# A change to a kernel

A Trainium2 kernel in raw Bass. Each change is traced through the code before it is run; then its result is given, and at the end why.

## The inputs

From the reference program:

~~~python
kernel_name = 'mk_lm_tower_d1_tok_ids768_r4_317f6e'
~~~

The reference program's inputs, by name, type and shape:

~~~text
x: int32 [16, 128]
mask_BS_i1_0: int32 [16, 128]
L0_tok_tok_table: float32 [30522, 192]
L0_tok_seg_table: float32 [2, 192]
L0_tok_pos_table: float32 [128, 192]
L0_tok_gamma: float32 [192]
L0_tok_beta: float32 [192]
L0_attn_qA: float32 [192, 48]
L0_attn_qB: float32 [48, 192]
L0_attn_kA: float32 [192, 48]
L0_attn_kB: float32 [48, 192]
L0_attn_vA: float32 [192, 48]
L0_attn_vB: float32 [48, 192]
L0_attn_o_w: float32 [192, 192]
L0_ffn_w_fc: float32 [768, 192]
L0_ffn_b_fc: float32 [768]
L0_ffn_w_proj: float32 [192, 768]
L0_ffn_b_proj: float32 [192]
L0_ffn_alpha_e: float32 [3]
L0_ffn_alpha_r: float32 [3]
~~~

## The kernel

This version passes the check below.

~~~python
import concourse.bass as bass
from concourse import mybir
from contextlib import ExitStack
B, T, D = 16, 128, 192
HEADS, HD = 6, 32
RANK = 48
HID = 768
KH = D // 2
KC = 2 * D // 128
PARTS = [(k, 128, "hi") for k in range(KC)] + [(0, 128, "lo"), (1, D - 128, "lo")]
HPB = HEADS // 2
PB = 512
VW = HD + 1
GROUP = 4
NG = B // GROUP
GT = GROUP * T
HC = HID // 128
EPS = 1e-5
MASKED = -1e30
SCALE = float(HD) ** -0.5
EMBEDS, RATIOS = (96, 144, 192), (2, 3, 4)
NC9 = len(EMBEDS) * len(RATIOS)
LAG_S, LAG_PV, LAG_OW, LAG_X2 = 1, 2, 3, 4
LEAD_EMB, LEAD_ST0, LEAD_LN0, LEAD_LN1 = 4, 3, 2, 1
FIRST, LAST = -LEAD_EMB, B - 1 + LAG_X2
N0 = 2 * KC
NCOEF = N0 + HC + 1
AHEAD = 4
EARLY = 0
EARLY_COEFS = 8
COEF_STEPS = {-1: range(8, 10), 0: range(10, 12), 1: range(12, NCOEF)}
SPLIT_STEPS = {0: range(0, 2), 1: range(2, 4), 2: range(4, N0), 3: range(N0, N0 + 2),
               B - LEAD_EMB: range(N0 + 2, N0 + 4), B - LEAD_EMB + 1: range(N0 + 4, NCOEF)}
STEADY = (LAG_X2 + 1, B - LEAD_EMB)
DRAIN = B + LAG_S
HID_PE = {"inside": {DRAIN - 1: range(0, 1), DRAIN: range(2, 3)},
          "behind": {DRAIN - 1: range(1, 2), DRAIN + 1: range(3, HC)}}
HID_ACT = {DRAIN: range(0, 1), DRAIN + 1: range(1, 3), DRAIN + 2: range(3, HC)}
HID_DVE = {DRAIN + 1: range(0, 1), DRAIN + 2: range(1, HC)}
def lm_layer(nc, ids_seg, tok_table, rows_in, pos_rope, qkv_low_rank, o_w, w_fc, b_fc, w_proj, mixing, out):
    fp32, bf16, f32r = mybir.dt.float32, mybir.dt.bfloat16, mybir.dt.float32r
    ALU, ACT, AX = mybir.AluOpType, mybir.ActivationFunctionType, mybir.AxisListType
    ctx = ExitStack()
    with ctx:
        def sb(name, shape, dt=fp32):
            return ctx.enter_context(nc.sbuf_tensor(name, shape, dt))
        def sem(name):
            return ctx.enter_context(nc.semaphore(name))
        ids_seg_sb = sb("ids_seg_sb", [T, 2 * B], mybir.dt.int32)
        ids_sb, seg_i = ids_seg_sb[:, 0:B], ids_seg_sb[:, B:2 * B]
        seg_f = sb("seg_f", [T, B])
        rows_sb = sb("rows_sb", [T, 5 * D])
        seg_rows, gamma_sb, beta_sb = rows_sb[:, 0:2 * D], rows_sb[:, 2 * D:3 * D], rows_sb[:, 3 * D:4 * D]
        bproj_sb = rows_sb[:, 4 * D:5 * D]
        seg_diff = sb("seg_diff", [T, D])
        pos_rope_sb = sb("pos_rope_sb", [T, D + 4 * HD])
        pos_sb, cos_sb = pos_rope_sb[:, 0:D], pos_rope_sb[:, D:D + 2 * HD]
        sin_sb = pos_rope_sb[:, D + 2 * HD:D + 4 * HD]
        proj_sb = sb("proj_sb", [RANK, 3 * 2 * D + 3 * D])
        projA, projB = proj_sb[:, 0:3 * 2 * D], proj_sb[:, 3 * 2 * D:3 * 3 * D]
        wqkv = {"hi": sb("wqkv_hi", [128, KC * 3 * D], f32r), "lo": sb("wqkv_lo", [128, 2 * 3 * D], f32r)}
        wo_sb = sb("wo_sb", [KH, 2 * D])
        w0 = sb("w0", [128, KC * HID])
        w0_part = {"hi": sb("w0_hi", [128, KC * HID], f32r), "lo": sb("w0_lo", [128, 2 * HID], f32r)}
        w1 = sb("w1", [128, HC * D])
        w1_parts = sb("w1_parts", [128, HC * 2 * D], f32r)
        bfc_sb = sb("bfc_sb", [128, HC])
        b0 = sb("b0", [128, HC])
        b1 = sb("b1", [T, D])
        mixing_sb = sb("mixing_sb", [NC9, 2 * D + HID + 2])
        m_in_sb, m_out_sb = mixing_sb[:, 0:2 * D], mixing_sb[:, 2 * D:2 * D + HID]
        alphas = mixing_sb[:, 2 * D + HID:]
        mix = sb("mix", [NC9, 2 * D + 2])
        mix_part = {"hi": sb("mix_hi", [NC9, 2 * D + 2], f32r), "lo": sb("mix_lo", [NC9, 2 * D + 2], f32r)}
        m_out_r = sb("m_out_r", [NC9, HID], f32r)
        ones9 = sb("ones9", [NC9, T])
        ones_r = sb("ones_r", [NC9, T], f32r)
        coef0 = sb("coef0", [128, KC * HID])
        coef1 = sb("coef1", [128, HC * (D + 1)])
        coef_b = sb("coef_b", [T, D])
        ident = sb("ident", [128, 128])
        ident_b = sb("ident_b", [128, 128], bf16)
        causal = sb("causal", [128, T], bf16)
        half_neg = sb("half_neg", [T, 1])
        eps_sb = sb("eps_sb", [T, 1])
        H = sb("H", [T, B * D])
        seg_add = sb("seg_add", [T, D])
        emb_sum = sb("emb_sum", [T, D])
        bn = [sb(f"bn{k}", [T, 6]) for k in range(3)]
        mv = [sb(f"mv{k}", [T, 2]) for k in range(3)]
        ve = [sb(f"ve{k}", [T, 1]) for k in range(3)]
        rstd = [sb(f"rstd{k}", [T, 1]) for k in range(3)]
        x1 = sb("x1", [T, D])
        x1_parts = sb("x1_parts", [T, 2 * D])
        x1T = sb("x1T", [128, KC * T], f32r)
        cos_part = sb("cos_part", [T, 2 * D])
        sin_part = sb("sin_part", [T, 2 * D])
        qk = sb("qk", [T, 2 * D])
        qkT = sb("qkT", [KH, 4 * T])
        vaug = sb("vaug", [T, B * HEADS * VW])
        nmax = sb("nmax", [T, HEADS])
        p = sb("p", [T, HEADS * T])
        pT = sb("pT", [T, HEADS * T])
        rsum = sb("rsum", [T, HEADS])
        o = sb("o", [T, D])
        oT = sb("oT", [KH, 2 * T])
        x2 = sb("x2", [T, D])
        x2_parts = sb("x2_parts", [T, 2 * D])
        x2T = sb("x2T", [128, KC * B * T], f32r)
        h_act = [sb(f"h_act{k}", [128, GT]) for k in range(3)]
        hT = {"hi": sb("hT_hi", [128, HC * GT], f32r), "lo": sb("hT_lo", [128, HC * GT], f32r)}
        def pb(name, banks=1):
            return ctx.enter_context(nc.psum_tensor(name, [128, banks * PB], fp32))
        ps_qk, ps_v, ps_pv, ps_ow, ps_x = (pb(f"ps_{n}")[:, :] for n in ("qk", "v", "pv", "ow", "x"))
        ps_s = pb("ps_s", HPB)
        s_bank = [ps_s[:, j * PB:(j + 1) * PB] for j in range(HPB)]
        s_all = ps_s[:, :].rearrange("p (j n) -> p j n", j=HPB)[:, :, 0:2 * T]
        ps_w = [ps_qk, ps_v, *s_bank, ps_pv]
        ps_c = [ps_ow, ps_x]
        ps_h = [ps_x, ps_qk, ps_v]
        ps_y = [*s_bank, ps_pv]
        ids_in = sem("ids_in")
        emb_in = sem("emb_in")
        attn_in = sem("attn_in")
        mixing_in = sem("mixing_in")
        ffn_in = sem("ffn_in")
        tok_in = [sem(f"tok_in{b}") for b in range(B)]
        tok_rows = sem("tok_rows")
        pool_c = sem("pool_c")
        consts_done = sem("consts_done")
        seg_done = sem("seg_done")
        wqkv_ps = sem("wqkv_ps")
        wqkv_hi = sem("wqkv_hi")
        wqkv_lo = sem("wqkv_lo")
        w_hi = sem("w_hi")
        w_lo = sem("w_lo")
        mix_done = sem("mix_done")
        mix_hi = sem("mix_hi")
        mix_lo = sem("mix_lo")
        coef_ps = sem("coef_ps")
        coef_done = sem("coef_done")
        mixed = sem("mixed")
        emb_done = sem("emb_done")
        stats = [sem(f"stats{k}") for k in range(3)]
        rstd_done = [sem(f"rstd_done{k}") for k in range(3)]
        ve_done = [sem(f"ve_done{k}") for k in range(3)]
        bn_done = [sem(f"bn_done{k}") for k in range(3)]
        seg_added = sem("seg_added")
        emb_summed = sem("emb_summed")
        scaled = sem("scaled")
        h1_done = sem("h1_done")
        rope_parts = sem("rope_parts")
        rsum_done = sem("rsum_done")
        norm0_done = sem("norm0_done")
        h0_done = sem("h0_done")
        x1_norm = sem("x1_norm")
        x1_hi = sem("x1_hi")
        x1_done = sem("x1_done")
        x1T_ps = sem("x1T_ps")
        x1T_done = sem("x1T_done")
        qk_ps = sem("qk_ps")
        v_ps = sem("v_ps")
        v_done = sem("v_done")
        qk_done = sem("qk_done")
        qkT_ps = sem("qkT_ps")
        qkT_done = sem("qkT_done")
        s_ps = sem("s_ps")
        max_done = sem("max_done")
        p_done = sem("p_done")
        pT_ps = sem("pT_ps")
        pT_done = sem("pT_done")
        pv_ps = sem("pv_ps")
        o_done = sem("o_done")
        oT_ps = sem("oT_ps")
        oT_done = sem("oT_done")
        ow_ps = sem("ow_ps")
        x2_norm = sem("x2_norm")
        x2_hi = sem("x2_hi")
        x2_done = sem("x2_done")
        x2T_ps = sem("x2T_ps")
        x2T_done = sem("x2T_done")
        res_done = sem("res_done")
        h_ps = sem("h_ps")
        h_done = sem("h_done")
        h_hi = sem("h_hi")
        h_split = sem("h_split")
        h_used = sem("h_used")
        row_ps = sem("row_ps")
        half_added = sem("half_added")
        y_done = sem("y_done")
        stored = sem("stored")
        block = ctx.enter_context(nc.Block())
        def row(t, b):
            return t[:, bass.ts(b, D)]
        def pipeline(eng, step, after=None):
            for t in range(FIRST, STEADY[0]):
                step(t)
                if after:
                    after(t)
            with eng.Fori(STEADY[0], STEADY[1]) as t:
                step(t)
            for t in range(STEADY[1], LAST + 1):
                step(t)
                if after:
                    after(t)
        def wait_apart(eng, sem, count):
            if not isinstance(count, int):
                eng.wait_ge(sem, 1)
            eng.wait_ge(sem, count)
        def is_row(t, d):
            return not isinstance(t, int) or 0 <= t - d < B
        def later(t, d=0):
            return not isinstance(t, int) or t - d >= 1
        def early(t):
            return isinstance(t, int) and t < EARLY
        def embed(eng, b):
            eng.tensor_tensor(seg_add[:, :], seg_diff[:, :],
                              seg_f[:, bass.ds(b, 1)].to_broadcast([T, D]), ALU.mult).then_inc(seg_added, 1)
            wait_apart(eng, seg_added, b + 1)
            eng.tensor_tensor(emb_sum[:, :], seg_add[:, :], pos_sb, ALU.add).then_inc(emb_summed, 1)
            wait_apart(eng, emb_summed, b + 1)
            eng.wait_ge(tok_rows, b + 1)
            eng.tensor_tensor(row(H, b), row(H, b), emb_sum[:, :], ALU.add).then_inc(emb_done, 1)
        def scale_shift(eng, b):
            wait_apart(eng, norm0_done, b + 1)
            eng.tensor_tensor(row(H, b), row(H, b), gamma_sb, ALU.mult).then_inc(scaled, 1)
            wait_apart(eng, scaled, b + 1)
            eng.tensor_tensor(row(H, b), row(H, b), beta_sb, ALU.add).then_inc(h0_done, 1)
        def chunk0(k, half):
            return slice(k * HID + half * HID // 2, k * HID + (half + 1) * HID // 2)
        @block.sync
        def _(sp):
            sp.dma_start(ids_seg_sb[:, :], ids_seg).then_inc(ids_in, 16)
            sp.dma_start(rows_sb[:, :], rows_in.partition_broadcast(T)).then_inc(emb_in, 16)
            sp.dma_start(mixing_sb[:, :], mixing).then_inc(mixing_in, 16)
            for b in range(B):
                sp.wait_ge(tok_in[b], 16)
                sp.sem_inc(tok_rows, 1)
                if b == AHEAD - 1:
                    sp.dma_start(w0[:, :].rearrange("p (k n) -> p k n", k=KC),
                                 w_fc.rearrange("(k p) n -> p k n", p=128)).then_inc(ffn_in, 16)
                    sp.dma_start(w1[:, :].rearrange("p (c n) -> p c n", c=HC),
                                 w_proj.rearrange("(c p) n -> p c n", p=128)).then_inc(ffn_in, 16)
                    sp.dma_start(bfc_sb[:, :], b_fc).then_inc(ffn_in, 16)
            with sp.Fori(0, NG - 1) as g:
                sp.wait_ge(y_done, g * GROUP + GROUP)
                sp.dma_start(out[bass.ts(g, GROUP), :, :].rearrange("b t d -> t b d"),
                             H[:, bass.ts(g, GROUP * D)].rearrange("t (b d) -> t b d", d=D))\
                  .then_inc(stored, 16)
            for b in range(B - GROUP, B):
                sp.wait_ge(y_done, b + 1)
                sp.dma_start(out[b, :, :], row(H, b)).then_inc(stored, 16)
            sp.wait_ge(stored, 16 * (NG - 1 + GROUP))
        @block.gpsimd
        def _(pool):
            pool.wait_ge(ids_in, 16)
            def gather(b):
                pool.indirect_dma_start(out=row(H, b), out_offset=None, in_=tok_table,
                                        in_offset=bass.IndirectOffsetOnAxis(ap=ids_sb[:, b:b + 1], axis=0))\
                    .then_inc(tok_in[b], 16)
            for b in range(AHEAD):
                gather(b)
            pool.memset(ident[:, :], 0.0).then_inc(pool_c, 1)
            pool.memset(ident_b[:, :], 0.0).then_inc(pool_c, 1)
            pool.memset(causal[:, :], 0.0).then_inc(pool_c, 1)
            pool.memset(vaug[:, :].rearrange("p (n e) -> p n e", e=VW)[:, :, HD:VW], 1.0).then_inc(pool_c, 1)
            pool.memset(half_neg[:, :], -0.5).then_inc(pool_c, 1)
            pool.memset(eps_sb[:, :], EPS).then_inc(pool_c, 1)
            pool.memset(ones9[:, :], 1.0).then_inc(pool_c, 1)
            pool.wait_ge(pool_c, 7)
            for m in (ident, ident_b):
                pool.affine_select(out=m[:, :], in_=m[:, :], compare_op=ALU.not_equal, fill=1.0, base=0,
                                   pattern=[[-1, 128]], channel_multiplier=1).then_inc(consts_done, 1)
            pool.affine_select(out=causal[:, :], in_=causal[:, :], compare_op=ALU.is_ge, fill=MASKED, base=0,
                               pattern=[[-1, T]], channel_multiplier=1).then_inc(consts_done, 1)
            def inv_std(k, b):
                wait_apart(pool, stats[k], b + 1)
                pool.tensor_tensor(ve[k][:, :], mv[k][:, 1:2], eps_sb[:, :], ALU.add).then_inc(ve_done[k], 1)
                pool.wait_ge(ve_done[k], b + 1)
                pool.tensor_tensor(rstd[k][:, :], ve[k][:, :], half_neg[:, :], ALU.pow)\
                    .then_inc(rstd_done[k], 1)
            def step(t):
                if is_row(t, -LEAD_LN0) and not early(t):
                    scale_shift(pool, t + LEAD_LN0)
                if is_row(t, -LEAD_ST0):
                    inv_std(0, t + LEAD_ST0)
                if is_row(t, -LEAD_EMB) and not early(t):
                    if isinstance(t, int) and t == EARLY:
                        pool.wait_ge(emb_done, t + LEAD_EMB)
                    embed(pool, t + LEAD_EMB)
                if is_row(t, LAG_OW):
                    inv_std(2, t - LAG_OW)
                if is_row(t, -LEAD_LN0):
                    inv_std(1, t + LEAD_LN0)
            def between(t):
                begin = AHEAD + (t - FIRST if t < 0 else -FIRST + 2 * t)
                for b in range(begin, min(begin + (1 if t < 0 else 2), B)):
                    gather(b)
                for n in SPLIT_STEPS.get(t, ()):
                    if n < N0 + HC:
                        pool.wait_ge(w_hi, n + 1)
                    if n < 4:
                        w, rows = chunk0(n // 2, n % 2), 128 if n < 2 else D - 128
                        pool.tensor_tensor(w0_part["lo"][0:rows, w], w0[0:rows, w],
                                           w0_part["hi"][0:rows, w].bitcast(fp32), ALU.subtract).then_inc(w_lo, 1)
                    elif N0 <= n < N0 + HC:
                        m = n - N0
                        pool.tensor_tensor(w1_parts[:, (2 * m + 1) * D:(2 * m + 2) * D], w1[:, m * D:(m + 1) * D],
                                           w1_parts[:, 2 * m * D:(2 * m + 1) * D].bitcast(fp32), ALU.subtract)\
                            .then_inc(w_lo, 1)
            pipeline(pool, step, between)
            pool.wait_ge(mixed, NCOEF)
            with pool.Fori(0, NG) as g:
                wait_apart(pool, x2_done, g * GROUP + GROUP)
                rows = H[:, bass.ts(g, GROUP * D)].rearrange("t (b d) -> t b d", d=D)
                pool.tensor_tensor(rows, rows, b1[:, :].unsqueeze(1).to_broadcast([T, GROUP, D]), ALU.add)\
                    .then_inc(res_done, 1)
        @block.scalar
        def _(act):
            act.dma_start(pos_rope_sb[:, :], pos_rope).then_inc(emb_in, 16)
            act.dma_start(proj_sb[:, :], qkv_low_rank).then_inc(attn_in, 16)
            act.dma_start(wo_sb[:, :].rearrange("p (c n) -> p c n", c=2),
                          o_w.rearrange("(c p) n -> p c n", p=KH)).then_inc(attn_in, 16)
            act.wait_ge(mix_done, 2)
            act.copy(mix_part["hi"][:, :], mix[:, :]).then_inc(mix_hi, 1)
            act.copy(m_out_r[:, :], m_out_sb).then_inc(mix_hi, 1)
            act.wait_ge(pool_c, 7)
            act.copy(ones_r[:, :], ones9[:, :]).then_inc(mix_hi, 1)
            for n in range(2 * KC):
                w = slice(n // 2 * 3 * D + n % 2 * 2 * D, n // 2 * 3 * D + (2 + n % 2) * D)
                act.wait_ge(wqkv_ps, n + 1)
                act.copy(wqkv["hi"][:, w], ps_w[n][:, 0:(2 - n % 2) * D]).then_inc(wqkv_hi, 1)
            def coefficients_out(n):
                act.wait_ge(coef_ps, n + 1)
                if n < N0:
                    dst, w = coef0[:, chunk0(n // 2, n % 2)], HID // 2
                elif n < N0 + HC:
                    dst, w = coef1[:, (n - N0) * (D + 1):(n - N0 + 1) * (D + 1)], D + 1
                else:
                    dst, w = coef_b[:, :], D
                act.copy(dst, ps_c[n % 2][:, 0:w]).then_inc(coef_done, 1)
            for n in range(EARLY_COEFS):
                coefficients_out(n)
            def high_part(dst, x):
                return act.copy(dst[:, 0:D].bitcast(f32r), x[:, :])
            def exponentials(slots):
                for h in slots:
                    e = act.activation(p[:, h * T:(h + 1) * T], s_bank[h // 2][:, (h % 2) * T:(h % 2 + 1) * T],
                                       ACT.Exp, bias=nmax[:, h:h + 1])
                return e
            def step(t):
                if is_row(t, LAG_X2):
                    b = t - LAG_X2
                    act.wait_ge(x2_norm, b + 1)
                    if later(t, LAG_X2):
                        act.wait_ge(x2T_ps, b)
                    high_part(x2_parts, x2).then_inc(x2_hi, 1)
                if is_row(t, -LEAD_LN1):
                    b = t + LEAD_LN1
                    act.wait_ge(x1_norm, b + 1)
                    if later(t, -LEAD_LN1):
                        act.wait_ge(x1T_ps, b)
                    high_part(x1_parts, x1).then_inc(x1_hi, 1)
                if isinstance(t, int):
                    for n in COEF_STEPS.get(t - 1, ()):
                        coefficients_out(n)
                if is_row(t, 0):
                    b = t
                    act.wait_ge(v_ps, b + 1)
                    act.copy(vaug[:, bass.ts(b, HEADS * VW)].rearrange("p (h e) -> p h e", e=VW)[:, :, 0:HD],
                             ps_v[:, 0:D].rearrange("p (h e) -> p h e", e=HD)).then_inc(v_done, 1)
                if is_row(t, LAG_S):
                    b = t - LAG_S
                    act.wait_ge(max_done, b + 1)
                    if later(t, LAG_S):
                        act.wait_ge(pT_ps, b)
                    exponentials(range(0, 4)).then_inc(p_done, 1)
                if is_row(t, LAG_S):
                    exponentials(range(4, HEADS)).then_inc(p_done, 1)
                if is_row(t, -LEAD_LN1):
                    b = t + LEAD_LN1
                    act.wait_ge(x1T_ps, b + 1)
                    if later(t, -LEAD_LN1):
                        act.wait_ge(qk_ps, b)
                    act.copy(x1T[:, :], ps_v[:, 0:KC * T]).then_inc(x1T_done, 1)
                if is_row(t, 0):
                    b = t
                    act.wait_ge(qkT_ps, b + 1)
                    if later(t):
                        act.wait_ge(s_ps, b)
                    act.copy(qkT[:, :], ps_qk[0:KH, 0:4 * T]).then_inc(qkT_done, 1)
                if is_row(t, LAG_S):
                    b = t - LAG_S
                    act.wait_ge(pT_ps, b + 1)
                    if later(t, LAG_S):
                        act.wait_ge(pv_ps, b)
                    act.copy(pT[:, :].rearrange("p (j n) -> p j n", j=HPB), s_all).then_inc(pT_done, 1)
                if is_row(t, LAG_PV):
                    b = t - LAG_PV
                    act.wait_ge(oT_ps, b + 1)
                    if later(t, LAG_PV):
                        act.wait_ge(ow_ps, b)
                    act.copy(oT[:, :], ps_pv[0:KH, 0:2 * T]).then_inc(oT_done, 1)
                if is_row(t, LAG_X2):
                    b = t - LAG_X2
                    act.wait_ge(x2T_ps, b + 1)
                    act.copy(x2T[:, :].rearrange("p (k n) -> p k n", k=KC)[:, :, bass.ts(b, T)],
                             ps_ow[:, 0:KC * T].rearrange("p (k n) -> p k n", k=KC)).then_inc(x2T_done, 1)
            def gelu(g, m):
                act.wait_ge(h_ps, g * HC + m + 1)
                if m >= 3 or later(g, 0):
                    act.wait_ge(h_split, g * HC + m - 2)
                act.activation(h_act[m % 3][:, :], ps_h[m % 3][:, :], ACT.Gelu_apprx_tanh,
                               bias=b0[:, m:m + 1]).then_inc(h_done, 1)
            def between(t):
                for n in SPLIT_STEPS.get(t, ()):
                    act.wait_ge(mixed, n + 1)
                    if n < N0:
                        w = chunk0(n // 2, n % 2)
                        act.copy(w0_part["hi"][:, w], w0[:, w]).then_inc(w_hi, 1)
                    elif n < N0 + HC:
                        m = n - N0
                        act.copy(w1_parts[:, 2 * m * D:(2 * m + 1) * D], w1[:, m * D:(m + 1) * D])\
                           .then_inc(w_hi, 1)
                for m in HID_ACT.get(t, ()):
                    gelu(0, m)
            pipeline(act, step, between)
            with act.Fori(1, NG) as g:
                for m in range(HC):
                    gelu(g, m)
        @block.vector
        def _(dve):
            dve.wait_ge(ids_in, 16)
            dve.wait_ge(emb_in, 2 * 16)
            dve.tensor_copy(seg_f[:, :], seg_i).then_inc(seg_done, 1)
            dve.tensor_tensor(pos_sb, pos_sb, seg_rows[:, 0:D], ALU.add).then_inc(seg_done, 1)
            dve.tensor_tensor(seg_diff[:, :], seg_rows[:, D:2 * D], seg_rows[:, 0:D], ALU.subtract)\
               .then_inc(seg_done, 1)
            dve.wait_ge(mixing_in, 16)
            dve.tensor_scalar(mix[:, 0:2 * D], m_in_sb, alphas[:, 0:1], alphas[:, 1:2],
                              ALU.mult, ALU.mult).then_inc(mix_done, 1)
            dve.tensor_tensor(mix[:, 2 * D:2 * D + 2], alphas[:, 0:1].to_broadcast([NC9, 2]),
                              alphas[:, 1:2].to_broadcast([NC9, 2]), ALU.mult).then_inc(mix_done, 1)
            dve.wait_ge(seg_done, 3)
            def layer_stats(k, b, x):
                dve.bn_stats(bn[k][:, :], x).then_inc(bn_done[k], 1)
                wait_apart(dve, bn_done[k], b + 1)
                dve.bn_aggr(mv[k][:, :], bn[k][:, :]).then_inc(stats[k], 1)
            def normalize(k, b, dst, x, done):
                dve.wait_ge(rstd_done[k], b + 1)
                dve.tensor_scalar(dst, x, mv[k][:, 0:1], rstd[k][:, 0:1], ALU.subtract, ALU.mult)\
                   .then_inc(done, 1)
            def low_part(dst, x, hi, b):
                dve.wait_ge(hi, b + 1)
                return dve.tensor_tensor(dst[:, D:2 * D].bitcast(f32r), x[:, :], dst[:, 0:D], ALU.subtract)
            def step(t):
                if is_row(t, -LEAD_LN0):
                    b = t + LEAD_LN0
                    normalize(0, b, row(H, b), row(H, b), norm0_done)
                    if early(t):
                        scale_shift(dve, b)
                if is_row(t, LAG_X2):
                    b = t - LAG_X2
                    normalize(2, b, x2[:, :], row(H, b), x2_norm)
                if is_row(t, -LEAD_LN1):
                    b = t + LEAD_LN1
                    normalize(1, b, x1[:, :], row(H, b), x1_norm)
                if is_row(t, -LEAD_EMB) and early(t):
                    embed(dve, t + LEAD_EMB)
                if is_row(t, -LEAD_ST0):
                    b = t + LEAD_ST0
                    wait_apart(dve, emb_done, b + 1)
                    if later(t, -LEAD_ST0):
                        dve.wait_ge(norm0_done, b)
                    layer_stats(0, b, row(H, b))
                if is_row(t, LAG_X2):
                    b = t - LAG_X2
                    low_part(x2_parts, x2, x2_hi, b).then_inc(x2_done, 1)
                if is_row(t, -LEAD_LN1):
                    b = t + LEAD_LN1
                    low_part(x1_parts, x1, x1_hi, b).then_inc(x1_done, 1)
                if is_row(t, 0):
                    b = t
                    half = HD // 2
                    def heads(x):
                        return x[:, 0:2 * D].rearrange("p (w h e) -> p w h e", w=2, e=HD)
                    def table(x, part):
                        t3 = x.rearrange("p (w e) -> p w e", w=2)[:, :, part]
                        return t3.unsqueeze(2).to_broadcast([T, 2, HEADS, part.stop - part.start])
                    first, second, whole = slice(0, half), slice(half, HD), slice(0, HD)
                    dve.wait_ge(qk_ps, b + 1)
                    if later(t, 0):
                        dve.wait_ge(qk_done, b)
                    dve.tensor_tensor(heads(cos_part), heads(ps_qk), table(cos_sb, whole), ALU.mult)\
                       .then_inc(rope_parts, 1)
                    dve.tensor_tensor(heads(sin_part)[:, :, :, first], heads(ps_qk)[:, :, :, second],
                                      table(sin_sb, first), ALU.mult).then_inc(rope_parts, 1)
                    dve.tensor_tensor(heads(sin_part)[:, :, :, second], heads(ps_qk)[:, :, :, first],
                                      table(sin_sb, second), ALU.mult).then_inc(rope_parts, 1)
                    dve.wait_ge(rope_parts, 3 * b + 3)
                    if later(t, 0):
                        dve.wait_ge(qkT_ps, b)
                    dve.tensor_tensor(qk[:, :], cos_part[:, :], sin_part[:, :], ALU.add).then_inc(qk_done, 1)
                if is_row(t, LAG_S):
                    b = t - LAG_S
                    dve.wait_ge(s_ps, b + 1)
                    if later(t, LAG_S):
                        dve.wait_ge(p_done, 2 * b)
                    dve.tensor_reduce(nmax[:, :].rearrange("p (j c) -> p j c", c=2),
                                      s_all.rearrange("p j (c k) -> p j c k", k=T), AX.X, ALU.max,
                                      negate=True).then_inc(max_done, 1)
                if is_row(t, LAG_PV):
                    b = t - LAG_PV
                    pv3 = ps_pv[:, 0:HEADS * VW].rearrange("p (h e) -> p h e", e=VW)
                    dve.wait_ge(pv_ps, b + 1)
                    dve.reciprocal(rsum[:, :].unsqueeze(2), pv3[:, :, HD:VW]).then_inc(rsum_done, 1)
                    dve.wait_ge(rsum_done, b + 1)
                    if later(t, LAG_PV):
                        dve.wait_ge(oT_ps, b)
                    dve.tensor_tensor(o[:, :].rearrange("p (h e) -> p h e", e=HD), pv3[:, :, 0:HD],
                                      rsum[:, :].unsqueeze(2).to_broadcast([T, HEADS, HD]), ALU.mult)\
                       .then_inc(o_done, 1)
                if is_row(t, LAG_OW):
                    b = t - LAG_OW
                    dve.wait_ge(ow_ps, b + 1)
                    dve.tensor_tensor(row(H, b), row(H, b), ps_ow[:, 0:D], ALU.add).then_inc(h1_done, 1)
                    wait_apart(dve, h1_done, b + 1)
                    if later(t, LAG_OW):
                        dve.wait_ge(x2_norm, b)
                    layer_stats(2, b, row(H, b))
                if is_row(t, -LEAD_LN0):
                    b = t + LEAD_LN0
                    wait_apart(dve, h0_done, b + 1)
                    if later(t, -LEAD_LN0):
                        dve.wait_ge(x1_norm, b)
                    layer_stats(1, b, row(H, b))
            def mix_weights(n):
                dve.wait_ge(ffn_in, 3 * 16)
                dve.wait_ge(coef_done, n + 1)
                if n < N0:
                    w = chunk0(n // 2, n % 2)
                    dve.tensor_tensor(w0[:, w], w0[:, w], coef0[:, w], ALU.mult).then_inc(mixed, 1)
                elif n < N0 + HC:
                    m = n - N0
                    w, c = slice(m * D, (m + 1) * D), m * (D + 1)
                    dve.tensor_tensor(b0[:, m:m + 1], bfc_sb[:, m:m + 1], coef1[:, c + D:c + D + 1], ALU.mult)
                    dve.tensor_tensor(w1[:, w], w1[:, w], coef1[:, c:c + D], ALU.mult).then_inc(mixed, 1)
                else:
                    dve.tensor_tensor(b1[:, :], bproj_sb, coef_b[:, :], ALU.mult).then_inc(mixed, 1)
            def split_hidden(g, m):
                w, x = slice(m * GT, (m + 1) * GT), h_act[m % 3][:, :]
                dve.wait_ge(h_done, g * HC + m + 1)
                if later(g, 0):
                    dve.wait_ge(h_used, (g - 1) * HC + m + 1)
                dve.tensor_copy(hT["hi"][:, w], x).then_inc(h_hi, 1)
                dve.wait_ge(h_hi, g * HC + m + 1)
                dve.tensor_tensor(hT["lo"][:, w], x, hT["hi"][:, w].bitcast(fp32), ALU.subtract)\
                   .then_inc(h_split, 1)
            def fold_low_parts():
                dve.wait_ge(mix_hi, 3)
                dve.tensor_tensor(mix_part["lo"][:, :], mix[:, :], mix_part["hi"][:, :].bitcast(fp32),
                                  ALU.subtract).then_inc(mix_lo, 1)
                for n in range(4):
                    rows = slice(0, 128 if n < 2 else D - 128)
                    w = slice(n // 2 * 3 * D + n % 2 * 2 * D, n // 2 * 3 * D + (2 + n % 2) * D)
                    dve.wait_ge(wqkv_hi, n + 1)
                    dve.tensor_tensor(wqkv["lo"][rows, w], ps_w[n][rows, 0:(2 - n % 2) * D],
                                      wqkv["hi"][rows, w].bitcast(fp32), ALU.subtract).then_inc(wqkv_lo, 1)
            def between(t):
                if t == -3:
                    fold_low_parts()
                for n in SPLIT_STEPS.get(t, ()):
                    mix_weights(n)
                for m in HID_DVE.get(t, ()):
                    split_hidden(0, m)
            pipeline(dve, step, between)
            def residual(g, r):
                x = row(H, g * GROUP + r)
                dve.tensor_tensor(x, x, ps_y[r][:, 0:D], ALU.add).then_inc(half_added, 1)
                dve.wait_ge(half_added, g * GROUP + r + 1)
                dve.tensor_tensor(x, x, ps_y[r][:, D:2 * D], ALU.add).then_inc(y_done, 1)
            with dve.Fori(0, NG - 1) as g:
                for m in range(HC - 1):
                    split_hidden(g + 1, m)
                dve.wait_ge(h_used, g * HC + HC)
                dve.wait_ge(res_done, g + 1)
                for r in range(GROUP):
                    residual(g, r)
                split_hidden(g + 1, HC - 1)
            dve.wait_ge(res_done, NG)
            for r in range(GROUP):
                dve.wait_ge(row_ps, r + 1)
                residual(NG - 1, r)
        @block.tensor
        def _(pe):
            pe.wait_ge(attn_in, 2 * 16)
            for n in range(2 * KC):
                k = n // 2
                for i, j in enumerate((0, 1) if n % 2 == 0 else (2,)):
                    mm = pe.matmul(ps_w[n][:, i * D:(i + 1) * D],
                                   projA[:, j * 2 * D + k * 128:j * 2 * D + (k + 1) * 128],
                                   projB[:, j * D:(j + 1) * D], start=True, stop=True)
                mm.then_inc(wqkv_ps, 1)
            def coefficients(n):
                if n >= 2:
                    pe.wait_ge(coef_done, n - 1)
                dst = ps_c[n % 2]
                for i, part in enumerate(("hi", "lo")):
                    x, ends = mix_part[part], dict(start=(i == 0), stop=(i == 1))
                    if n < N0:
                        k, half = n // 2, n % 2
                        mm = pe.matmul(dst[:, 0:HID // 2], x[:, k * 128:(k + 1) * 128],
                                       m_out_r[:, half * HID // 2:(half + 1) * HID // 2], **ends)
                    elif n < N0 + HC:
                        m = n - N0
                        mm = pe.matmul(dst[:, 0:D + 2], m_out_r[:, m * 128:(m + 1) * 128],
                                       x[:, D:2 * D + 2], **ends)
                    else:
                        mm = pe.matmul(dst[:, 0:D], ones_r[:, :], x[:, 0:D], **ends)
                mm.then_inc(coef_ps, 1)
            pe.wait_ge(mix_hi, 3)
            pe.wait_ge(mix_lo, 1)
            pe.wait_ge(consts_done, 3)
            for n in range(EARLY_COEFS):
                coefficients(n)
            pe.wait_ge(wqkv_hi, 2 * KC)
            pe.wait_ge(wqkv_lo, 4)
            def split_matmul(dst, lhsT, rhs):
                for i, (k, rows, part) in enumerate(PARTS):
                    mm = pe.matmul(dst, lhsT(k, rows, part), rhs(k, rows, part), start=(i == 0),
                                   stop=(i == len(PARTS) - 1))
                return mm
            def hidden(g, m, n):
                if not isinstance(n, int) or n >= 3:
                    pe.wait_ge(h_done, n - 2)
                split_matmul(ps_h[m % 3][:, :],
                             lambda k, rows, part: w0_part[part][0:rows, k * HID + m * 128:k * HID + (m + 1) * 128],
                             lambda k, rows, part: x2T[0:rows, bass.ds(g * GT + k * (B * T), GT)])\
                    .then_inc(h_ps, 1)
            def step(t):
                if is_row(t, 0):
                    b = t
                    pe.wait_ge(x1T_done, b + 1)
                    x1_chunk = lambda k, rows, part: x1T[0:rows, k * T:(k + 1) * T]
                    split_matmul(ps_v[:, 0:D], x1_chunk, lambda k, rows, part:
                                 wqkv[part][0:rows, (3 * k + 2) * D:(3 * k + 3) * D]).then_inc(v_ps, 1)
                    if later(t, 0):
                        pe.wait_ge(qkT_done, b)
                    split_matmul(ps_qk[:, 0:2 * D], x1_chunk, lambda k, rows, part:
                                 wqkv[part][0:rows, 3 * k * D:(3 * k + 2) * D]).then_inc(qk_ps, 1)
                if is_row(t, LAG_S):
                    b = t - LAG_S
                    pe.wait_ge(qkT_done, b + 1)
                    if later(t, LAG_S):
                        pe.wait_ge(pT_done, b)
                    for c in range(2):
                        for j in range(HPB):
                            pe.matmul(s_bank[j][:, c * T:(c + 1) * T], ident_b[:, :], causal[:, :],
                                      start=True, stop=False)
                        for j in range(HPB):
                            part = slice(j * HD, (j + 1) * HD)
                            mm = pe.matmul(s_bank[j][:, c * T:(c + 1) * T], qkT[part, c * T:(c + 1) * T],
                                           qkT[part, (2 + c) * T:(3 + c) * T], start=False,
                                           stop=True)
                    mm.then_inc(s_ps, 1)
                if is_row(t, LAG_OW):
                    b = t - LAG_OW
                    pe.wait_ge(oT_done, b + 1)
                    if later(t, LAG_X2):
                        pe.wait_ge(x2T_done, b - 1)
                    elif later(t, LAG_OW):
                        pe.wait_ge(h1_done, b)
                    for c in range(2):
                        mm = pe.matmul(ps_ow[:, 0:D], oT[:, c * T:(c + 1) * T], wo_sb[:, c * D:(c + 1) * D],
                                       start=(c == 0), stop=(c == 1))
                    mm.then_inc(ow_ps, 1)
                if is_row(t, LAG_PV):
                    b = t - LAG_PV
                    pe.wait_ge(pT_done, b + 1)
                    pe.wait_ge(v_done, b + 1)
                    if later(t, LAG_PV):
                        pe.wait_ge(oT_done, b)
                    for h in range(HEADS):
                        s = 2 * (h % HPB) + h // HPB
                        mm = pe.matmul(ps_pv[:, h * VW:(h + 1) * VW], pT[:, s * T:(s + 1) * T],
                                       vaug[:, bass.ds(b * (HEADS * VW) + h * VW, VW)], start=True, stop=True,
                                       skip_group_check=True)
                    mm.then_inc(pv_ps, 1)
                if is_row(t, 0):
                    b = t
                    pe.wait_ge(qk_done, b + 1)
                    for c in range(4):
                        mm = pe.transpose(ps_qk[0:KH, c * T:(c + 1) * T], qk[:, c * KH:(c + 1) * KH], ident[:, :])
                    mm.then_inc(qkT_ps, 1)
                if is_row(t, -LEAD_LN1):
                    b = t + LEAD_LN1
                    pe.wait_ge(x1_done, b + 1)
                    if later(t, -LEAD_LN1):
                        pe.wait_ge(v_done, b)
                    for k in range(KC):
                        mm = pe.transpose(ps_v[:, k * T:(k + 1) * T], x1_parts[:, k * 128:(k + 1) * 128],
                                          ident[:, :])
                    mm.then_inc(x1T_ps, 1)
                if isinstance(t, int) and t in HID_PE["inside"]:
                    pe.wait_ge(w_hi, N0 + HC)
                    pe.wait_ge(w_lo, 4 + HC)
                    for m in HID_PE["inside"][t]:
                        hidden(0, m, m)
                if is_row(t, LAG_PV):
                    b = t - LAG_PV
                    pe.wait_ge(o_done, b + 1)
                    for c in range(2):
                        mm = pe.transpose(ps_pv[0:KH, c * T:(c + 1) * T], o[:, c * KH:(c + 1) * KH], ident[:, :])
                    mm.then_inc(oT_ps, 1)
                if is_row(t, LAG_X2):
                    b = t - LAG_X2
                    pe.wait_ge(x2_done, b + 1)
                    if not isinstance(b, int) or b + 1 < B:
                        pe.wait_ge(h1_done, b + 2)
                    else:
                        pe.wait_ge(x2T_done, b)
                    for k in range(KC):
                        mm = pe.transpose(ps_ow[:, k * T:(k + 1) * T], x2_parts[:, k * 128:(k + 1) * 128],
                                          ident[:, :])
                    mm.then_inc(x2T_ps, 1)
                if is_row(t, LAG_S):
                    b = t - LAG_S
                    for h in range(HEADS):
                        if h in (0, 4):
                            pe.wait_ge(p_done, 2 * b + 1 + h // 4)
                        mm = pe.transpose(s_bank[h // 2][:, (h % 2) * T:(h % 2 + 1) * T],
                                          p[:, h * T:(h + 1) * T], ident[:, :])
                    mm.then_inc(pT_ps, 1)
            def result(g, m, rows=range(GROUP)):
                for r in rows:
                    if m == 0 and later(g, 0):
                        pe.wait_ge(y_done, (g - 1) * GROUP + r + 1)
                    w = slice(m * GT + r * T, m * GT + (r + 1) * T)
                    pe.matmul(ps_y[r][:, 0:2 * D], hT["hi"][:, w], w1_parts[:, 2 * m * D:(2 * m + 2) * D],
                              start=(m == 0), stop=(m == HC - 1), skip_group_check=True)
                    mm = pe.matmul(ps_y[r][:, 0:D], hT["lo"][:, w], w1_parts[:, 2 * m * D:(2 * m + 1) * D],
                                   start=False, stop=(m == HC - 1), skip_group_check=True)
                return mm
            def between(t):
                for n in COEF_STEPS.get(t, ()):
                    coefficients(n)
                if t == LAG_OW - 1:
                    pe.wait_ge(coef_done, NCOEF)
                for m in HID_PE["behind"].get(t, ()):
                    hidden(0, m, m)
            pipeline(pe, step, between)
            pe.wait_ge(x2T_done, B)
            def overlapped(g):
                hidden(g + 1, 0, (g + 1) * HC)
                for m in range(HC):
                    if m + 1 < HC:
                        hidden(g + 1, m + 1, (g + 1) * HC + m + 1)
                    pe.wait_ge(h_split, g * HC + m + 1)
                    result(g, m).then_inc(h_used, 1)
            overlapped(0)
            with pe.Fori(1, NG - 1) as g:
                overlapped(g)
            for r in range(GROUP):
                for m in range(HC):
                    if r == 0:
                        pe.wait_ge(h_split, (NG - 1) * HC + m + 1)
                    mm = result(NG - 1, m, [r])
                mm.then_inc(row_ps, 1)
def kernel(**inputs):
    import numpy as np
    import concourse.bacc as bacc
    from concourse.bass_utils import run_bass_kernel_spmd
    a = {k: np.asarray(v) for k, v in inputs.items()}
    t = lambda k: a[k].T
    f = np.float32
    inv = f(1.0) / np.power(f(10000.0), np.arange(0, HD, 2, dtype=f) / f(HD))
    angle = np.outer(np.arange(T, dtype=f), inv).astype(f)
    scale = f(SCALE)
    cos, sin = np.cos(angle).astype(f), np.sin(angle).astype(f)
    arrays = {
        "ids_seg": np.concatenate([t("x"), t("mask_BS_i1_0")], axis=1),
        "tok_table": a["L0_tok_tok_table"],
        "rows_in": np.concatenate([a["L0_tok_seg_table"].reshape(-1), a["L0_tok_gamma"], a["L0_tok_beta"],
                                   a["L0_ffn_b_proj"]]),
        "pos_rope": np.concatenate([a["L0_tok_pos_table"][:T], cos * scale, cos * scale, cos, cos,
                                    -sin * scale, sin * scale, -sin, sin], axis=1),
        "qkv_low_rank": np.concatenate([t(f"L0_attn_{w}A") for w in "qqkkvv"]
                                       + [a[f"L0_attn_{w}B"] for w in "qkv"], axis=1),
        "o_w": a["L0_attn_o_w"],
        "w_fc": np.concatenate([t("L0_ffn_w_fc")] * 2, axis=0),
        "b_fc": a["L0_ffn_b_fc"].reshape(HC, 128).T,
        "w_proj": t("L0_ffn_w_proj"),
        "mixing": np.concatenate([
            np.array([[d % D < e for d in range(2 * D)] for e in EMBEDS for _ in RATIOS], dtype=f),
            np.array([[h < r * e for h in range(HID)] for e in EMBEDS for r in RATIOS], dtype=f),
            np.repeat(a["L0_ffn_alpha_e"], len(RATIOS))[:, None],
            np.tile(a["L0_ffn_alpha_r"], len(EMBEDS))[:, None]], axis=1),
    }
    arrays = {k: np.ascontiguousarray(v) for k, v in arrays.items()}
    nc = bacc.Bacc("TRN2", target_bir_lowering=False, num_devices=1)
    args = [nc.dram_tensor(f"in_{k}", v.shape, mybir.dt.from_np(v.dtype), kind="ExternalInput").ap()
            for k, v in arrays.items()]
    out = nc.dram_tensor("out_0", (B, T, D), mybir.dt.float32, kind="ExternalOutput").ap()
    lm_layer(nc, *args, out)
    r = run_bass_kernel_spmd(nc, [{f"in_{k}": v for k, v in arrays.items()}], core_ids=[0])
    return r.results[0]["out_0"]
~~~

## The check

Each version is built for the chip and then run in the instruction-level simulator with its race detector on. The run must end, and the outputs must be finite and agree with the reference within bounds. A version can fail by a data race, a semaphore race, a deadlock, NaN or inf, wrong values, a read of memory that it has not written, or a refusal by the build. The simulator fills memory that was never written with NaN and refuses most reads of bytes that still belong to an earlier tile.

## Change 1, to the kernel above

~~~diff
--- before.py
+++ after.py
@@ -111,7 +111,11 @@
         hT = {"hi": sb("hT_hi", [128, HC * GT], f32r), "lo": sb("hT_lo", [128, HC * GT], f32r)}
         def pb(name, banks=1):
             return ctx.enter_context(nc.psum_tensor(name, [128, banks * PB], fp32))
-        ps_qk, ps_v, ps_pv, ps_ow, ps_x = (pb(f"ps_{n}")[:, :] for n in ("qk", "v", "pv", "ow", "x"))
+        ps_qkv = pb("ps_qkv", 2)
+        ps_qk, ps_v = ps_qkv[:, 0:PB], ps_qkv[:, PB:2 * PB]
+        QKV = 3 * D // 2
+        qkv = ps_qkv[:, PB - QKV:PB + QKV]
+        ps_pv, ps_ow, ps_x = (pb(f"ps_{n}")[:, :] for n in ("pv", "ow", "x"))
         ps_s = pb("ps_s", HPB)
         s_bank = [ps_s[:, j * PB:(j + 1) * PB] for j in range(HPB)]
         s_all = ps_s[:, :].rearrange("p (j n) -> p j n", j=HPB)[:, :, 0:2 * T]
@@ -158,8 +162,7 @@
         x1_done = sem("x1_done")
         x1T_ps = sem("x1T_ps")
         x1T_done = sem("x1T_done")
-        qk_ps = sem("qk_ps")
-        v_ps = sem("v_ps")
+        qkv_ps = sem("qkv_ps")
         v_done = sem("v_done")
         qk_done = sem("qk_done")
         qkT_ps = sem("qkT_ps")
@@ -366,9 +369,9 @@
                         coefficients_out(n)
                 if is_row(t, 0):
                     b = t
-                    act.wait_ge(v_ps, b + 1)
+                    act.wait_ge(qkv_ps, 2 * b + 2)
                     act.copy(vaug[:, bass.ts(b, HEADS * VW)].rearrange("p (h e) -> p h e", e=VW)[:, :, 0:HD],
-                             ps_v[:, 0:D].rearrange("p (h e) -> p h e", e=HD)).then_inc(v_done, 1)
+                             qkv[:, 2 * D:3 * D].rearrange("p (h e) -> p h e", e=HD)).then_inc(v_done, 1)
                 if is_row(t, LAG_S):
                     b = t - LAG_S
                     act.wait_ge(max_done, b + 1)
@@ -381,7 +384,7 @@
                     b = t + LEAD_LN1
                     act.wait_ge(x1T_ps, b + 1)
                     if later(t, -LEAD_LN1):
-                        act.wait_ge(qk_ps, b)
+                        act.wait_ge(qkv_ps, 2 * b)
                     act.copy(x1T[:, :], ps_v[:, 0:KC * T]).then_inc(x1T_done, 1)
                 if is_row(t, 0):
                     b = t
@@ -488,14 +491,14 @@
                         t3 = x.rearrange("p (w e) -> p w e", w=2)[:, :, part]
                         return t3.unsqueeze(2).to_broadcast([T, 2, HEADS, part.stop - part.start])
                     first, second, whole = slice(0, half), slice(half, HD), slice(0, HD)
-                    dve.wait_ge(qk_ps, b + 1)
+                    dve.wait_ge(qkv_ps, 2 * b + 2)
                     if later(t, 0):
                         dve.wait_ge(qk_done, b)
-                    dve.tensor_tensor(heads(cos_part), heads(ps_qk), table(cos_sb, whole), ALU.mult)\
+                    dve.tensor_tensor(heads(cos_part), heads(qkv), table(cos_sb, whole), ALU.mult)\
                        .then_inc(rope_parts, 1)
-                    dve.tensor_tensor(heads(sin_part)[:, :, :, first], heads(ps_qk)[:, :, :, second],
+                    dve.tensor_tensor(heads(sin_part)[:, :, :, first], heads(qkv)[:, :, :, second],
                                       table(sin_sb, first), ALU.mult).then_inc(rope_parts, 1)
-                    dve.tensor_tensor(heads(sin_part)[:, :, :, second], heads(ps_qk)[:, :, :, first],
+                    dve.tensor_tensor(heads(sin_part)[:, :, :, second], heads(qkv)[:, :, :, first],
                                       table(sin_sb, second), ALU.mult).then_inc(rope_parts, 1)
                     dve.wait_ge(rope_parts, 3 * b + 3)
                     if later(t, 0):
@@ -642,12 +645,12 @@
                     b = t
                     pe.wait_ge(x1T_done, b + 1)
                     x1_chunk = lambda k, rows, part: x1T[0:rows, k * T:(k + 1) * T]
-                    split_matmul(ps_v[:, 0:D], x1_chunk, lambda k, rows, part:
-                                 wqkv[part][0:rows, (3 * k + 2) * D:(3 * k + 3) * D]).then_inc(v_ps, 1)
                     if later(t, 0):
                         pe.wait_ge(qkT_done, b)
-                    split_matmul(ps_qk[:, 0:2 * D], x1_chunk, lambda k, rows, part:
-                                 wqkv[part][0:rows, 3 * k * D:(3 * k + 2) * D]).then_inc(qk_ps, 1)
+                    for i in range(2):
+                        split_matmul(qkv[:, i * QKV:(i + 1) * QKV], x1_chunk, lambda k, rows, part:
+                                     wqkv[part][0:rows, 3 * k * D + i * QKV:3 * k * D + (i + 1) * QKV])\
+                            .then_inc(qkv_ps, 1)
                 if is_row(t, LAG_S):
                     b = t - LAG_S
                     pe.wait_ge(qkT_done, b + 1)
~~~

### Trace

1. The hunks in order.
- Hunk 1: `ps_qk` and `ps_v` become the two banks of one tensor `ps_qkv` (1024 fp32 columns). `QKV` = 288, and `qkv` = `ps_qkv[:, 224:800]` straddles the bank boundary at column 512.
- Hunk 2: `qk_ps` and `v_ps` are replaced by one semaphore `qkv_ps`.
- Hunk 3: the ScalarE V copy waits `qkv_ps >= 2b+2` and reads `qkv[:, 384:576]`.
- Hunk 4: the ScalarE `x1T` copy waits `qkv_ps >= 2b` in place of `qk_ps >= b`.
- Hunk 5: the VectorE rope waits `qkv_ps >= 2b+2` and reads `heads(qkv)` = `qkv[:, 0:384]`.
- Hunk 6: TensorE issues two `split_matmul` groups of 288 columns, each adding 1 to `qkv_ps`, both behind `qkT_done >= b`.

2. Space and shapes. PSUM holds 2 + 3 + 3 = 8 banks, as before. Group i=0 writes absolute columns 224..511 (bank `ps_qk`), and group i=1 writes 512..799 (bank `ps_v`). Each output lies within one bank and is 288 <= 512 wide, so the one-bank limit on a matmul output holds.

3. Values. `wqkv` chunk k holds q,k in columns `3kD..3kD+384` and v in `3kD+384..3kD+576`, as written by `act.copy(wqkv["hi"][:, w], ...)`. The new right operands are `3kD + 0..288` and `3kD + 288..576`. For k=2 "hi" the end is 1152+576 = 1728 = `KC*3*D`. For "lo" with k=1 the end is 1152 = `2*3*D`, and its 64 rows are the ones `fold_low_parts` writes. The lambda uses `i` inside the same trip. So `qkv` column c equals projection column c: q at 0..191, k at 192..383, v at 384..575. Each group opens with `start=True` in its own bank. The numbers match the old layout.

4. Where the pieces land.
- q: absolute 224..415, bank 0.
- k: absolute 416..607, so heads 0..2 in bank 0 and heads 3..5 (512..607) in bank 1.
- v: absolute 608..799, bank 1.

The rope therefore now reads bank 1 (`ps_v[:, 0:96]`), which VectorE did not touch inside `step` before. The VectorE operand spans two banks within one tensor row; the Trainium skill page "Advanced Engine Details and Errata" says trn2 lets one instruction read several PSUM banks.

5. Semaphore counts. TensorE adds 2 per row, one on the last matmul of each group. Row 0 reaches 2, row 7 reaches 16, row 15 reaches 32. The waits are 2, 16, 32 for `2b+2`, and `2b` = 2 for the `x1T` copy of row 1. All increments come from one engine. The Trainium skill page "TensorE: Matmul & The Clock Gate" states that matmuls start and end in program order, so a value of 2b+2 means both groups of row b are complete. Every wait is reachable, and no other instruction increments `qkv_ps`.

6. Is a cycle created by moving `pe.wait_ge(qkT_done, b)` ahead of the V part? `qkT_done` reaches b from ScalarE step b-1, which needs `qkT_ps >= b` from TensorE step b-1. That is earlier in the TensorE stream. `x1T_done >= b+1` also comes from ScalarE step b-1, ahead of the `qkT` copy. Nothing waits forward, so no deadlock arises.

7. Writes of the new groups against earlier readers.
- Bank 0: its last reader is `act.copy(qkT[:, :], ps_qk[0:KH, 0:4 * T])` for row b-1, closed by `qkT_done >= b`. The rope reads of row b-1 precede `qk_done`, which TensorE awaited in step b-1.
- Bank 1: `act.copy(x1T[:, :], ps_v[:, 0:KC * T])` for row b is closed by `x1T_done >= b+1`. The V copy of row b-1 is closed by `pe.wait_ge(v_done, b)` in step b-1.
- Row 0: `wqkv_hi >= 6` and `wqkv_lo >= 4` cover the `ps_w` use of both banks.

The incoming side is ordered.

8. Later writes against the new rope read of bank 1. In TensorE step t, after the groups, `pe.wait_ge(qk_done, b + 1)` precedes the `ps_qk` transposes, and the `ps_v` transposes of `x1_parts` (columns 0..383) come after that. `qk_done` is raised by the add that follows `dve.wait_ge(rope_parts, 3 * b + 3)`, so all three rope reads have finished. The overwrite of `ps_v[:, 0:96]` is behind the reads. In step 15 the same wait precedes later `hidden` writes into `ps_h[1]` and `ps_h[2]`. That suspicion closes on `qk_done`.

9. The `x1T` copy of row b+1 reads bank 1 after `x1T_ps >= b+2`. That increment follows the `qk_done >= b+1` wait on TensorE, so this ScalarE read is after the rope of row b. The next rope waits `qkv_ps >= 2b+4`, which follows `x1T_done >= b+2`. Both directions are ordered.

10. The V copy against the rope. Can ScalarE and VectorE be in bank 1 together? ScalarE: `act.wait_ge(qkv_ps, 2 * b + 2)`, then a read of absolute 608..799 on 128 partitions. VectorE: `dve.wait_ge(qkv_ps, 2 * b + 2)`, then three reads covering 224..607, which include 512..607 on 128 partitions.

Run row 0. ScalarE in step 0 passes `x1_norm >= 2` and the `coefficients_out` for n=8,9, then waits `qkv_ps >= 2`. VectorE in step 0 does `low_part` for x1 row 1 (waits `x1_hi >= 2`, raised before the V copy), then waits `qkv_ps >= 2`. VectorE has no wait on `v_done`. ScalarE has no wait on `rope_parts` or `qk_done` before the copy. `pe.wait_ge(v_done, b)` with b = t+1 comes after the groups and orders only TensorE.

For row 7 both wait for 16, plus `qk_done >= 7` on VectorE, which is its own earlier result. For row 15 both wait for 32. The same increment releases both engines on every row.

In the passing version the V copy read `ps_v` and the rope read `ps_qk`, two different banks. Now they share bank 1 in all four quadrants. The Trainium skill page "PSUM — Partial Sum Buffer" states that any two engines on one bank and quadrant at once collide, a ScalarE read with a VectorE read included, even at disjoint columns. The columns here are disjoint and both accesses are reads, which is that case. No line orders the pair, so this is a PSUM bank conflict.

11. The remaining users of the two banks, `ps_w`, `ps_h` with `gelu` and the q/k transposes, keep whole-bank views with the same extents as before. Their waits are unchanged, and step 8 covered the one new reader.

12. Weighing. Shapes, values, semaphore counts and write ordering hold (steps 2 to 9). The one fault is step 10: unordered ScalarE and VectorE reads of bank 1, present on every row and first met at row 0. The residual doubt is whether the detector flags a read against a read at disjoint columns; the check lists bank conflicts among its races. The forecast is a data race by PSUM bank conflict at row 0.

Verdict before the run: it fails with a data race (chance of passing: 20 in 100).

### Result

The version failed with a data race.

~~~text
PsumBankConflict: PSUM bank conflict (core 0): Activation READ(ps_qkv) and the earlier DVE READ(ps_qkv) both use PSUM bank 1, partitions 0-31, and nothing orders them: the earlier instruction is DVE instruction #48 and engine Activation is only synchronized with DVE instructions through #42.
Prior Instruction I-1021 : DVE TensorTensor out=[dt.float32@sin_part_set+16:[[384, 128], [32, 12], [1, 16]]] in=[dt.float32@ps_qkv_set+224:[[1024, 128], [32, 12], [1, 16]], dt.float32@pos_rope_sb_set+272:[[320, 128], [32, 2], [0, 6], [1, 16]]] op=AluOpType.mult  update:S[rope_parts]++1
Current Instruction I-512 : ACT TensorCopy wait:S[qkv_ps]>=2 out=[dt.float32@vaug_set:[[3168, 128], [33, 6], [1, 32]]] in=[dt.float32@ps_qkv_set+608:[[1024, 128], [1, 192]]]  update:S[v_done]++1
~~~

## Trying a fix

Step 10 found this: I-512, the V copy from `ps_qkv` column 608, and I-1021, the third rope product from column 224, meet unordered in bank 1. A repair that leaves both reads in bank 1 must order them; `v_done` already marks the copy's end, so `dve` can wait for it before all three rope reads.

~~~diff
--- before.py
+++ after.py
@@ -493,4 +493,5 @@
                     first, second, whole = slice(0, half), slice(half, HD), slice(0, HD)
                     dve.wait_ge(qkv_ps, 2 * b + 2)
+                    dve.wait_ge(v_done, b + 1)
                     if later(t, 0):
                         dve.wait_ge(qk_done, b)
~~~

`v_done >= b + 1` puts the V copy of row b before all three rope reads, and the next copy already follows `qk_done` through the next row's groups on `pe`. The new risk is a deadlock, but before that copy `act` needs only `x2_norm`, `x1_norm`, earlier coefficients and `qkv_ps`, none raised after the rope of the same step. The count is one per row from one engine. A hidden second fault remains a small doubt. Chance of passing: 91 in 100.

The patched version passed the check.

The run confirms that the one added wait removes the reported conflict in the simulator; the patched version was not run on a chip. It cures the fault: every rope product reads both banks, so all three must be kept off the V copy, and they give up their overlap with it. A wait on `rope_parts` before the copy is the other place to mend. The forecast's "needs only" is false: `act` also waits for `x1T_ps` and `x2T_ps` there, counts raised in earlier steps.

## Why change 1 failed

The PSUM page that step 10 names gives the rule: two engines on one bank and quadrant at once collide, a read against a read included, even at disjoint columns. Before the change separate banks protected these lines: the copy read `ps_v` and the rope read `ps_qk`. That page reports `PSUM_COLLISION` and wrong read data on trn2, so on a chip the run could end with that error and wrong values whenever the two reads overlap in time in bank 1 (not run on a chip).

The trace in hindsight. Step 10 decided it: it found that nothing orders the two readers of bank 1 and named row 0, as the run reported. Step 4's column map made the finding possible, and it holds. One clause of step 12 is false: the check as printed names data races and semaphore races, and does not list bank conflicts among them. The doubt in step 12, whether a read against a read at disjoint columns is flagged, is settled: the message names two READs. The patched version adds only one wait and passes, which supports steps 2 to 9 in the simulator; it settles nothing about the chip.

To carry over. When a change moves data between PSUM banks, map each access's columns to banks and its partitions to quadrants, and check that any two engines now sharing a bank and quadrant are ordered. A common wait on the producer does not order two readers against each other.
